# A change to a kernel

A Trainium2 kernel in raw Bass. Each change is traced through the code before it is run; then its result is given, and at the end why.

## The inputs

From the reference program:

~~~python
kernel_name = 'mk_seq_postln_d1_jaxref_r4_6c9aba'
~~~

The reference program's inputs, by name, type and shape:

~~~text
L0_attn_x: float32 [1, 4096, 256]
L0_attn_Wq: float32 [256, 256]
L0_attn_bq: float32 [256]
L0_attn_Wk: float32 [256, 64]
L0_attn_bk: float32 [64]
L0_attn_Wv: float32 [256, 64]
L0_attn_bv: float32 [64]
L0_attn_Wo: float32 [256, 256]
L0_attn_bo: float32 [256]
L0_ffn_W_r: float32 [256, 256]
L0_ffn_W_k: float32 [256, 256]
L0_ffn_W_v: float32 [256, 256]
L0_ffn_mu_r: float32 [256]
L0_ffn_mu_k: float32 [256]
~~~

## The kernel

This version passes the check below. Parts that the changes do not touch are left out, as marked.

~~~python
from contextlib import ExitStack
import concourse.bass as bass
from concourse import mybir
F32 = mybir.dt.float32
BF16 = mybir.dt.bfloat16
ALU = mybir.AluOpType
ACT = mybir.ActivationFunctionType
AX_X = mybir.AxisListType.X
P = 128
HEADS = 16
GROUPS = 4
HPG = HEADS // GROUPS
WINDOW = 128
BLK = 128
SUB = 32
NSUB = BLK // SUB
TILE_KEYS = WINDOW + SUB
SB_BLKS = 4
SB = SB_BLKS * BLK
NTILE = GROUPS * NSUB
TPB = 3
NMAXB = -(-NTILE // TPB)
NSCORE = 2 * GROUPS
PARTS = 3
MPARTS = 2
Q_RUNS = (3, 2, 1)
K_PART = (0, 0, 0, 1, 1, 2)
NREP = sum(Q_RUNS)
VCOL = 32
MASKED = -1e30
X_BO = 3
THREE_BANKS = (1, 2, 3)
EPS = 1e-5
def attention_channel_mix(nc, x_nat, x_feat, w_first, w_rest, out):
    S, D = out.shape[1], out.shape[2]
    DH = D // HEADS
    DKV = GROUPS * DH
    DC = D // P
    NBLK = S // BLK
    NSB = S // SB
    QCH = D // P
    NCH = QCH + 1
    ROWS = NREP * DH
    SCALE = float(DH) ** -0.5
    assert 2 * DKV == P and ROWS == 96 and NBLK % SB_BLKS == 0 and NSB % 2 == 0
    N_COLS = NCH + 2 * DC
    MU_COL = NCH
    assert QCH * 2 == HPG and GROUPS * SUB == BLK
    out_blk = out.rearrange("b (t p) d -> (b t) p d", p=BLK)
    q_dram = nc.dram_tensor("q_parts", [2, SB_BLKS, QCH, PARTS, P, BLK], BF16, kind="Internal").ap()
    k_dram = nc.dram_tensor("k_parts", [PARTS, DKV, S], BF16, kind="Internal").ap()
    HEAD = 2
    SPILLS = 16 * PARTS * QCH
    FEWER = SPILLS - 16 * QCH * (SB_BLKS - HEAD)
    K_STACKS = 16 * NREP
    Q_STACKS = 16 * len(Q_RUNS)
    WINDOW_OPS = 4
    MAX_IN = 16 * MPARTS
    with ExitStack() as ctx:
        def sb(name, shape, dt=F32):
            return ctx.enter_context(nc.sbuf_tensor(name, shape, dt))
        def bank(name, dt=F32):
            return ctx.enter_context(nc.psum_tensor(name, [P, 512], dt))
        def sem(name):
            return ctx.enter_context(nc.semaphore(name))
# ... lines 66 to 68 left out
        first_f = sb("first_f", [P, NSUB, TILE_KEYS])
        first_mask = sb("first_mask", [P, NSUB, TILE_KEYS], BF16)
        first = sb("first", [P, N_COLS + DC * NCH * P])
        small_cols = first[:, 0:N_COLS]
# ... lines 73 to 85 left out
        parts = sb("parts", [P, NCH, PARTS, SB], BF16)
        qs = sb("qs", [P, 2, SB_BLKS, HPG, GROUPS, BLK], BF16)
        ks = sb("ks", [P, 2, GROUPS, WINDOW + SB], BF16)
        vals = sb("vals", [P, 2, SB_BLKS, GROUPS, VCOL])
        q_tiles = sb("q_tiles", [P, 2, NTILE, HPG * SUB], BF16)
        windows = sb("windows", [P, 2, GROUPS, NSUB, TILE_KEYS], BF16)
        neg_max = sb("neg_max", [P, NTILE])
        max_parts = sb("max_parts", [P, NTILE, MPARTS], BF16)
        max_rows = sb("max_rows", [P, 2, SUB], BF16)
        probs = sb("probs", [P, 2, NSCORE, HPG * BLK])
        att_t = sb("att_t", [P, HPG * BLK])
# ... lines 97 to 128 left out
        s_masks = sem("s_masks")
        s_zero = sem("s_zero")
        s_idle = sem("s_idle")
        s_first = sem("s_first")
        s_restw = sem("s_restw")
        s_x = [sem("s_x0"), sem("s_x1")]
        s_xbo = sem("s_xbo")
        s_xt = [sem("s_xt0"), sem("s_xt1")]
        s_proj = sem("s_proj")
        s_pcp = sem("s_pcp")
        s_vtr = sem("s_vtr")
        s_val = sem("s_val")
        s_hi = sem("s_hi")
        s_rest = sem("s_rest")
        s_mid = sem("s_mid")
        s_lo = sem("s_lo")
        s_spill_k = sem("s_spill_k")
        s_spill_q = sem("s_spill_q")
        s_stack = sem("s_stack")
        s_stack0 = sem("s_stack0")
        s_tiles = sem("s_tiles")
        h_x = sem("h_x")
        h_proj = sem("h_proj")
        h_hi = sem("h_hi")
        h_pcp = sem("h_pcp")
        h_rest = sem("h_rest")
        h_mid = sem("h_mid")
        h_lo = sem("h_lo")
        h_spill_k = sem("h_spill_k")
        h_spill_q = sem("h_spill_q")
        h_stack_k = sem("h_stack_k")
        h_stack_q = sem("h_stack_q")
        s_ones = sem("s_ones")
        s_stack_k = sem("s_stack_k")
        s_window = sem("s_window")
        s_window_v = sem("s_window_v")
        s_maxsc = sem("s_maxsc")
        s_max = sem("s_max")
        s_mx = sem("s_mx")
        s_maxrow = sem("s_maxrow")
        s_maxin = sem("s_maxin")
        s_score = sem("s_score")
        s_exp = sem("s_exp")
        s_prob = sem("s_prob")
        s_av = sem("s_av")
        s_att_t = sem("s_att_t")
        s_atr = sem("s_atr")
        s_recip = sem("s_recip")
        s_att = sem("s_att")
        s_ctr = sem("s_ctr")
        s_att_c = sem("s_att_c")
        s_wo_ps = sem("s_wo_ps")
        s_y1 = sem("s_y1")
        s_ln1 = sem("s_ln1")
        s_rstd1 = sem("s_rstd1")
        s_shift1 = sem("s_shift1")
        s_x2 = sem("s_x2")
        s_x2tr = sem("s_x2tr")
        s_x2t = sem("s_x2t")
        s_x2p = sem("s_x2p")
        s_diff = sem("s_diff")
        s_mix = sem("s_mix")
        s_r = sem("s_r")
        s_k = sem("s_k")
        s_tanh = sem("s_tanh")
        s_relu = sem("s_relu")
# ... lines 195 to 203 left out
        def later(t, n):
            return not isinstance(t, int) or t >= n
        def at(j, par, d):
            return (j + d) % SB_BLKS, par ^ ((j + d) // SB_BLKS & 1)
        head = slice(0, HEAD * BLK)
        def cols(s):
            return slice(HEAD * BLK if s == 0 else 0, SB)
        def sliding(par, j, g, n):
            src = ks[0:ROWS, par, g:g + n, j * BLK:j * BLK + TILE_KEYS]
            (lanes, rows), (g_step, _), (k_step, _) = src.ap
            return bass.AP(src.tensor, src.offset,
                           [[lanes, rows], [g_step, n], [k_step * SUB, NSUB], [k_step, TILE_KEYS]])
        def head_bank(m):
            return (gen0, gen1, av_ps)[m]
        def loaded(s, par):
            return s * 8 + 16 - 8 * par
        def scored(t, i):
            if isinstance(t, int) and t == 0:
                return i // 2 + 1
            return t * NSCORE - NSCORE // 2 + i + 1
        def max_bank(t, j, i):
            if j in THREE_BANKS and later(t, 2):
                return (max_ps[0], max_ps[1], proj_ps)[i % 3]
            return max_ps[i % 2]
        LAST = NBLK - 1
        FIN = NBLK - 4
        def value_bank(u):
            return proj_ps if u == LAST else av_ps
        def r_bank(u):
            return max_ps[1] if u >= FIN else gen0
        def k_bank(u):
            return max_ps[0] if u >= FIN else gen0
        block = ctx.enter_context(nc.Block())
        def run(eng, start, step, finish):
            def superblock(s, par, left=2):
                for j in range(SB_BLKS if left else SB_BLKS - 1):
                    step(s, j, par, project=left > 0, coming=left > 1, maxima=left > 0 or j < SB_BLKS - 1,
                         scores=True)
            start()
            superblock(0, 0)
            for s in range(1, NSB - 3):
                superblock(s, s % 2)
            for left in (2, 1, 0):
                superblock(NSB - 1 - left, (NSB - 1 - left) % 2, left)
            finish()
        def behind(t, j, scores, n):
            return later(t, n) and (scores or j - n < SB_BLKS)
        @block.sync
        def _(sp):
            def load_x(s, par):
                if later(s, 2):
                    sp.wait_ge(s_proj, (s - 1) * NCH)
                    sp.nop(nofuse=True)
                sp.dma_start(x_t[:, par, :, cols(s)], x_feat[s][:, :, cols(s)]).then_inc(s_xt[par], 16)
            def load_rows(s, par):
                if later(s, 2):
                    sp.wait_ge(s_xbo, (s - 1) * SB_BLKS)
                    sp.nop(nofuse=True)
                sp.dma_start(x_in[:, par], x_nat[s]).then_inc(s_x[par], 16)
            def spill_q(s, par, m):
                sp.wait_ge(s_lo, s * NCH + m + 2)
                sp.nop(nofuse=True)
                if s == 0:
                    for j in range(HEAD, SB_BLKS):
                        sp.dma_start(q_dram[0, j, m].rearrange("a p t -> p a t"),
                                     parts[:, 1 + m, :, j * BLK:(j + 1) * BLK]).then_inc(s_spill_q, 16)
                else:
                    for a in range(PARTS):
                        sp.dma_start(q_dram[par, :, m, a].rearrange("j p t -> p j t"),
                                     parts[:, 1 + m, a, :].rearrange("p (j t) -> p j t", t=BLK)).then_inc(s_spill_q, 16)
            def spill_k(s):
                sp.wait_ge(s_lo, s * NCH + 1)
                sp.nop(nofuse=True)
                c = cols(s)
                sp.dma_start(k_dram[:, :, bass.ds(s * SB + c.start, SB - c.start)].rearrange("a p t -> p a t"),
                             parts[0:DKV, 0, :, c]).then_inc(s_spill_k, 16)
            def stack_k(s, par):
                sp.wait_ge(s_spill_k, s * 16 + 16)
                if later(s, 2):
                    sp.wait_ge(s_score, scored(s * SB_BLKS - SB_BLKS - 1, NSCORE - 1))
                sp.nop(nofuse=True)
                for r in range(NREP):
                    src = k_dram[K_PART[r]].rearrange("(g d) t -> d g t", d=DH)
                    if not later(s, 1):
                        sp.dma_start(ks[r * DH:(r + 1) * DH, par, :, WINDOW + HEAD * BLK:], src[:, :, HEAD * BLK:SB]).then_inc(s_stack_k, 16)
                    else:
                        sp.dma_start(ks[r * DH:(r + 1) * DH, par],
                                     src[:, :, bass.ds(s * SB - WINDOW, WINDOW + SB)]).then_inc(s_stack_k, 16)
            def stack_q(s, par, blocks, done):
                sp.wait_ge(s_spill_q, s * SPILLS + SPILLS - FEWER)
                if later(s, 2):
                    sp.wait_ge(s_score, scored(s * SB_BLKS - SB_BLKS - 1, NSCORE - 1))
                for i, n in enumerate(Q_RUNS):
                    row = sum(Q_RUNS[:i]) * DH
                    sp.dma_start(qs[row:row + n * DH, par, blocks].rearrange("r j (m x) g t -> r (j m) (x g t)", m=QCH),
                                 q_dram[par, blocks, :, 0:n].rearrange("j m a (d y) t -> (a d) (j m) (y t)", d=DH)
                                 ).then_inc(done, 16)
            def head_spill_k():
                sp.wait_ge(h_lo, 1)
                sp.nop(nofuse=True)
                sp.dma_start(k_dram[:, :, head].rearrange("a p t -> p a t"), parts[0:DKV, 0, :, head]).then_inc(h_spill_k, 16)
            def head_spill_q(m):
                sp.wait_ge(h_lo, m + 2)
                sp.nop(nofuse=True)
                for j in range(HEAD):
                    sp.dma_start(q_dram[0, j, m].rearrange("a p t -> p a t"),
                                 parts[:, 1 + m, :, j * BLK:(j + 1) * BLK]).then_inc(h_spill_q, 16)
            def head_stack_k():
                sp.wait_ge(h_spill_k, 16)
                sp.nop(nofuse=True)
                for r in range(NREP // 2):
                    sp.dma_start(ks[r * DH:(r + 1) * DH, 0, :, WINDOW:WINDOW + HEAD * BLK],
                                 k_dram[K_PART[r], :, head].rearrange("(g d) t -> d g t", d=DH)).then_inc(h_stack_k, 16)
            def max_in(t, j, par):
                sp.wait_ge(s_maxrow, t + 1)
                sp.nop(nofuse=True)
                for a in range(MPARTS):
                    sp.dma_start(qs[ROWS + a:ROWS + a + 1, par, j].rearrange("a h g t -> a (h g t)"),
                                 max_rows[a::MPARTS, j % 2]).then_inc(s_maxin, 16)
            def store(t, buf):
                sp.wait_ge(s_out, t + 1)
                sp.nop(nofuse=True)
                sp.dma_start(out_blk[t], out_t[:, buf]).then_inc(s_store[buf], 16)
            def load_head():
                sp.dma_start(x_t[:, 0, :, head], x_feat[0][:, :, head]).then_inc(h_x, 16)
            def start():
                load_head()
                load_x(0, 0)
                load_x(1, 1)
                sp.dma_start(rest_w[:, :], w_rest).then_inc(s_restw, 16)
                head_spill_k()
                head_spill_q(0)
                head_spill_q(1)
                head_stack_k()
                spill_k(0)
                spill_q(0, 0, 0)
                spill_q(0, 0, 1)
                stack_k(0, 0)
                max_in(0, 0, 0)
                stack_q(0, 0, slice(HEAD, SB_BLKS), s_stack)
                spill_k(1)
            def step(s, j, par, project, coming, maxima, scores):
                t = s * SB_BLKS + j
                if j == 3 and s + 3 < NSB:
                    load_x(s + 3, 1 - par)
                ahead = project and later(s, 1)
                if ahead and j == 0:
                    spill_k(s + 1)
                    spill_q(s + 1, 1 - par, 0)
                    stack_k(s + 1, 1 - par)
                if maxima:
                    max_in(t + 1, *at(j, par, 1))
                if ahead and j == 0:
                    spill_q(s + 1, 1 - par, 1)
                if s == 0 and j == 0:
                    stack_k(1, 1)
                    spill_q(1, 1, 0)
                if s == 0 and j == 1:
                    spill_q(1, 1, 1)
                if project and j == 2:
                    stack_q(s + 1, 1 - par, slice(1, SB_BLKS), s_stack)
                if project and j == 1:
                    stack_q(s + 1, 1 - par, slice(0, 1), s_stack0)
                if coming and j == 3:
                    load_rows(s + 2, par)
                if project and j == 1:
                    if s == 0:
                        load_x(2, 0)
                        load_rows(1, 1)
                if behind(t, j, scores, 5):
                    store(t - 5, (j - 5) % 2)
            def finish():
                for u in range(LAST - 5, NBLK):
                    store(u, u % 2)
                for buf in range(2):
                    sp.wait_ge(s_store[buf], 16 * (NBLK // 2) + 1)
                    sp.nop(nofuse=True)
            run(sp, start, step, finish)
        @block.gpsimd
        def _(pool):
            def x_plus_bo(u):
                s, par, j = u // SB_BLKS, u // SB_BLKS % 2, u % SB_BLKS
                if u >= X_BO:
                    pool.wait_ge(s_y1, u - X_BO + 1)
                if u == 0:
                    pool.wait_ge(s_restw, 16)
                if j == 0:
                    pool.wait_ge(s_x[par], loaded(s, par))
                nc.gpsimd.tensor_tensor(x_bo[:, u % X_BO], x_in[:, par, j], bo_b, ALU.add).then_inc(s_xbo, 1)
            def low_part(s, m):
                pool.wait_ge(s_mid, s * NCH + m + 1)
                c = cols(s)
                nc.gpsimd.tensor_tensor(parts[:, m, 2, c], rest[:, m, c], parts[:, m, 1, c], ALU.subtract).then_inc(s_lo, 1)
            def head_low(m):
                pool.wait_ge(h_mid, m + 1)
                nc.gpsimd.tensor_tensor(parts[:, m, 2, head], rest[:, m, head], parts[:, m, 1, head], ALU.subtract).then_inc(h_lo, 1)
            def mask(t, i, buf):
                pool.wait_ge(s_exp, scored(t, i))
                pool.nop(nofuse=True)
                v = probs[:, buf, i].rearrange("p (h q) -> p h q", q=BLK)
                sign = 1 if i % 2 else -1
                nc.gpsimd.affine_select(out=v, in_=v, compare_op=ALU.is_ge if i % 2 else ALU.is_gt, fill=0.0,
                                        base=0, pattern=[[0, HPG], [sign, BLK]],
                                        channel_multiplier=-sign).then_inc(s_prob, 1)
            def rstd(u, var, mv, out_, shift, ready, done, shifted):
                pool.wait_ge(ready, u * 3 + 3)
                nc.gpsimd.tensor_tensor(out_[:, :], var[:, :], minus_half[:, :], ALU.pow).then_inc(done, 1)
                pool.wait_ge(done, u + 1)
                nc.gpsimd.tensor_scalar(shift[:, :], mv[:, 0:1], out_[:, 0:1], -1.0, ALU.mult,
                                        ALU.mult).then_inc(shifted, 1)
            def first_rstd(u):
                rstd(u, var1, mv1, rstd1, shift1, s_ln1, s_rstd1, s_shift1)
            def second_rstd(u):
                b = u % 2
                rstd(u, var2[b], mv2[b], rstd2[b], shift2[b], s_ln2, s_rstd2, s_shift2)
            def difference(u):
                pool.wait_ge(s_x2t, u + 1)
                if u:
                    pool.wait_ge(s_mix, u * 4)
                if u and u % SB_BLKS == 0:
                    pool.wait_ge(s_x2p, u // SB_BLKS)
                k0 = u % SB_BLKS * BLK
                nc.gpsimd.tensor_tensor(diff[:, :, :], x2_t[:, :, k0 + 1:k0 + 1 + BLK], x2_t[:, :, k0:k0 + BLK],
                                        ALU.subtract).then_inc(s_diff, 1)
            def constants():
# ... lines 429 to 434 left out
                pool.wait_ge(s_ident, 1)
                nc.gpsimd.affine_select(out=edge_f[ROWS:P, 0], in_=edge_f[ROWS:P, 0], compare_op=ALU.is_gt, fill=MASKED,
                                        base=0, pattern=[[1, SUB]], channel_multiplier=-1).then_inc(s_const, 1)
                nc.gpsimd.affine_select(out=edge_f[ROWS:P, 1], in_=edge_f[ROWS:P, 1], compare_op=ALU.is_ge, fill=MASKED,
                                        base=0, pattern=[[-1, SUB]], channel_multiplier=1).then_inc(s_const, 1)
                pool.wait_ge(s_const, 5)
                nc.gpsimd.memset(first_f[:, :, :], 0.0).then_inc(s_const, 1)
                pool.wait_ge(s_const, 6)
                nc.gpsimd.affine_select(out=first_f[:, :, :], in_=first_f[:, :, :], compare_op=ALU.is_ge, fill=MASKED,
                                        base=-WINDOW, pattern=[[SUB, NSUB], [1, TILE_KEYS]],
                                        channel_multiplier=0).then_inc(s_const, 1)
            def ones(par):
                if par:
                    pool.wait_ge(s_lo, NCH)
                else:
                    pool.wait_ge(h_lo, NCH)
                nc.gpsimd.memset(ks[ROWS:P, par], 1.0).then_inc(s_ones, 1)
                pool.wait_ge(s_ones, par + 1)
            def start():
                constants()
                head_low(0)
                head_low(1)
                head_low(2)
                ones(0)
                low_part(0, 0)
                low_part(0, 1)
                low_part(0, 2)
                ones(1)
                low_part(1, 0)
            def step(s, j, par, project, coming, maxima, scores):
                t = s * SB_BLKS + j
                ahead = project and later(s, 1)
# ... lines 467 to 526 left out
        def _(act):
            def high_part(s, m, ps=None):
                act.wait_ge(s_proj, s * NCH + m + 1)
                if later(s, 1):
                    if m:
                        act.wait_ge(s_spill_q, s * SPILLS - FEWER)
                        if s == 1:
                            act.wait_ge(h_spill_q, 16 * QCH * HEAD)
                    else:
                        act.wait_ge(s_spill_k, s * 16)
                        if s == 1:
                            act.wait_ge(h_spill_k, 16)
                c = cols(s)
                nc.scalar.activation(parts[:, m, 0, c], (ps or proj_ps)[:, c], ACT.Identity,
                                     bias=small_cols[:, m:m + 1]).then_inc(s_hi, 1)
                if m == 0:
                    if later(s, 1):
                        act.wait_ge(s_vtr, s)
                    nc.scalar.activation(kv_proj[:, c], (ps or proj_ps)[:, c], ACT.Identity,
                                         bias=small_cols[:, 0:1]).then_inc(s_pcp, 1)
            def middle_part(s, m):
                act.wait_ge(s_rest, s * NCH + m + 1)
                c = cols(s)
                nc.scalar.copy(parts[:, m, 1, c], rest[:, m, c]).then_inc(s_mid, 1)
            def head_high(m):
                if m == 0:
                    act.wait_ge(s_first, 16)
                act.wait_ge(h_proj, m + 1)
                nc.scalar.activation(parts[:, m, 0, head], head_bank(m)[:, head], ACT.Identity,
                                     bias=small_cols[:, m:m + 1]).then_inc(h_hi, 1)
                if m == 0:
                    nc.scalar.activation(kv_proj[:, head], head_bank(m)[:, head], ACT.Identity,
                                         bias=small_cols[:, 0:1]).then_inc(h_pcp, 1)
            def head_middle(m):
                act.wait_ge(h_rest, m + 1)
                nc.scalar.copy(parts[:, m, 1, head], rest[:, m, head]).then_inc(h_mid, 1)
            def exps(t, i, buf):
                act.wait_ge(s_score, scored(t, i))
                if i <= 1 and later(t, 2):
                    act.wait_ge(s_av, t - 1)
                nc.scalar.activation(probs[:, buf, i], score_ps[i % 2][:, :], ACT.Exp, scale=SCALE).then_inc(s_exp, 1)
            def window_copy(t, s, j, par, half):
                if half == 0:
                    if t == 0:
                        act.wait_ge(s_zero, 1)
                        act.wait_ge(h_stack_k, K_STACKS)
                    elif t == HEAD or j == 0:
                        act.wait_ge(s_stack_k, s * K_STACKS + K_STACKS)
                    if later(t, 2):
                        act.wait_ge(s_maxsc, (t - 1) * NMAXB)
                g, n = GROUPS // WINDOW_OPS * half, GROUPS // WINDOW_OPS
                nc.scalar.copy(windows[0:ROWS, j % 2, g:g + n], sliding(par, j, g, n)).then_inc(s_window, 1)
            def att_t_copy(u):
                act.wait_ge(s_av, u + 1)
                nc.scalar.copy(att_t[:, :], value_bank(u)[:, :]).then_inc(s_att_t, 1)
            def att_c_copy(u):
                act.wait_ge(s_ctr, u + 1)
                nc.scalar.copy(att_c[:, :, :],
                               value_bank(u)[:, 0:D].rearrange("p (c q) -> p c q", q=BLK)).then_inc(s_att_c, 1)
            def first_norm(u):
                act.wait_ge(s_shift1, u + 1)
                if u >= 3:
                    act.wait_ge(s_x2tr, u - 2)
                    act.wait_ge(s_y2, u - 2)
                nc.scalar.activation(x2[:, u % 3], y1[:, :], ACT.Identity, bias=shift1[:, 0:1],
                                     scale=rstd1[:, 0:1]).then_inc(s_x2, 1)
            def x2_t_copy(u):
                act.wait_ge(s_x2tr, u + 1)
                if u >= SB_BLKS:
                    act.wait_ge(s_mix, (u - 2) * 4)
                k0 = 1 + u % SB_BLKS * BLK
                nc.scalar.copy(x2_t[:, :, k0:k0 + BLK],
                               gen1[:, 0:DC * BLK].rearrange("p (c q) -> p c q", q=BLK)).then_inc(s_x2t, 1)
            def tanh(u):
                act.wait_ge(s_r, u + 1)
                if u >= FIN:
                    act.wait_ge(s_gated, u)
                nc.scalar.activation(tanh_r[:, :], r_bank(u)[:, 0:D], ACT.Tanh, scale=0.5).then_inc(s_tanh, 1)
            def relu(u):
                act.wait_ge(s_k, u + 1)
                nc.scalar.activation(relu_k[:, :, :], k_bank(u)[:, 0:DC * BLK].rearrange("p (c q) -> p c q", q=BLK),
                                     ACT.Relu).then_inc(s_relu, 1)
            def square(u):
                act.wait_ge(s_relu, u + 1)
                nc.scalar.activation(act_k[:, :, :], relu_k[:, :, :], ACT.Square).then_inc(s_act_k, 1)
            def second_norm(u):
                act.wait_ge(s_shift2, u + 1)
                if u >= 2:
                    act.wait_ge(s_store[u % 2], 16 * (u // 2) + 1)
                nc.scalar.activation(out_t[:, u % 2], y2[u % 2][:, :], ACT.Identity, bias=shift2[u % 2][:, 0:1],
                                     scale=rstd2[u % 2][:, 0:1]).then_inc(s_out, 1)
            def head_stack_k():
                act.wait_ge(h_spill_k, 16)
                for r in range(NREP // 2, NREP):
                    act.dma_start(ks[r * DH:(r + 1) * DH, 0, :, WINDOW:WINDOW + HEAD * BLK],
                                  k_dram[K_PART[r], :, head].rearrange("(g d) t -> d g t", d=DH)).then_inc(h_stack_k, 16)
            def head_stack_q():
                act.wait_ge(h_spill_q, 16 * QCH * HEAD)
                for i, n in enumerate(Q_RUNS):
                    row = sum(Q_RUNS[:i]) * DH
                    act.dma_start(qs[row:row + n * DH, 0, 0:HEAD].rearrange("r j (m x) g t -> r (j m) (x g t)", m=QCH),
                                  q_dram[0, 0:HEAD, :, 0:n].rearrange("j m a (d y) t -> (a d) (j m) (y t)", d=DH)
                                  ).then_inc(h_stack_q, 16)
            def first_rows():
                act.dma_start(x_in[:, 0], x_nat[0]).then_inc(s_x[0], 16)
            def loads():
                act.dma_start(first[:, :], w_first).then_inc(s_first, 16)
                act.wait_ge(s_const, 1)
                nc.scalar.activation(warm[:, :], minus_half[:, :], ACT.Exp)
            def start():
                loads()
                head_high(0)
                head_high(1)
                head_middle(0)
                head_high(2)
                head_middle(1)
                head_middle(2)
                high_part(0, 0, proj_ps)
                high_part(0, 1, max_ps[0])
                middle_part(0, 0)
                head_stack_k()
                head_stack_q()
                high_part(0, 2, max_ps[1])
                middle_part(0, 1)
                middle_part(0, 2)
                window_copy(0, 0, 0, 0, 0)
                window_copy(0, 0, 0, 0, 1)
                high_part(1, 0, gen0)
                high_part(1, 1, gen1)
                window_copy(1, 0, 1, 0, 0)
                window_copy(1, 0, 1, 0, 1)
                first_rows()
                middle_part(1, 0)
            def step(s, j, par, project, coming, maxima, scores):
                t = s * SB_BLKS + j
                ahead = project and later(s, 1)
                f1, f2, f3, f5 = (behind(t, j, scores, n) for n in (1, 2, 3, 5))
                more = maxima and (project or j < SB_BLKS - 2)
                s2 = s if j < SB_BLKS - 2 else s + 1
                j2, p2 = at(j, par, 2)
                if ahead and j == 0:
                    middle_part(s + 1, 1)
                if more:
                    window_copy(t + 2, s2, j2, p2, 0)
                if coming and j == 3:
                    high_part(s + 2, 0)
                if scores and t:
                    exps(t, 0, j % 2)
                if scores:
                    exps(t, 1, j % 2)
                if scores and t:
                    exps(t, 2, j % 2)
                if scores:
                    exps(t, 3, j % 2)
                if more:
                    window_copy(t + 2, s2, j2, p2, 1)
                    window_copy(t + 2, s2, j2, p2, 2)
                if f1:
                    att_t_copy(t - 1)
                if f2:
                    first_norm(t - 2)
                if scores and t:
                    exps(t, 4, j % 2)
                if f3:
                    tanh(t - 3)
                if scores:
                    exps(t, 5, j % 2)
                if coming and j == 3:
                    middle_part(s + 2, 0)
                if more:
                    window_copy(t + 2, s2, j2, p2, 3)
                if f5:
                    second_norm(t - 5)
                if ahead and j == 0:
                    high_part(s + 1, 2)
                if scores and t:
                    exps(t, 6, j % 2)
                if coming and j == 3:
                    high_part(s + 2, 1)
                if f3:
                    relu(t - 3)
                    square(t - 3)
                if scores:
                    exps(t, 7, j % 2)
                if f2:
                    x2_t_copy(t - 2)
                if ahead and j == 0:
                    middle_part(s + 1, 2)
                if f1:
                    att_c_copy(t - 1)
                if s == 0 and j == 0:
                    high_part(1, 2, av_ps)
                    middle_part(1, 1)
                    middle_part(1, 2)
            def finish():
                exps(LAST, 0, LAST % 2)
                exps(LAST, 1, LAST % 2)
                first_norm(LAST - 2)
                exps(LAST, 2, LAST % 2)
                att_t_copy(LAST - 1)
                exps(LAST, 3, LAST % 2)
# ... lines 728 to 759 left out
        def _(dve):
            def rest_part(s, m, ps=None):
                dve.wait_ge(s_hi, s * NCH + m + 1)
                if m == 0:
                    dve.wait_ge(s_pcp, s + 1)
                if later(s, 1):
                    dve.wait_ge(s_lo, s * NCH - NCH + m + 1)
                c = cols(s)
                nc.vector.scalar_tensor_tensor(out=rest[:, m, c], in0=(ps or proj_ps)[:, c],
                                               scalar=small_cols[:, m:m + 1], in1=parts[:, m, 0, c],
                                               op0=ALU.add, op1=ALU.subtract).then_inc(s_rest, 1)
            def head_rest(m):
                dve.wait_ge(h_hi, m + 1)
                if m == 0:
                    dve.wait_ge(h_pcp, 1)
                nc.vector.scalar_tensor_tensor(out=rest[:, m, head], in0=head_bank(m)[:, head],
                                               scalar=small_cols[:, m:m + 1], in1=parts[:, m, 0, head],
                                               op0=ALU.add, op1=ALU.subtract).then_inc(h_rest, 1)
            def val_copy(s, par):
                dve.wait_ge(s_vtr, s + 1)
                if later(s, 2):
                    dve.wait_ge(s_av, s * SB_BLKS - 3)
                nc.vector.tensor_copy(vals[:, par, :, :, 0:DH],
                                      proj_ps[:, 0:SB].rearrange("p (j x g d) -> p j x g d", x=2, g=GROUPS, d=DH)[:, :, 1]
                                      ).then_inc(s_val, 1)
            def tile_q(t, s, j, par):
                if t == 0:
                    dve.wait_ge(h_stack_q, Q_STACKS)
                elif j == 0:
                    dve.wait_ge(s_stack0, s * Q_STACKS)
                elif j == (HEAD if s == 0 else 1):
                    dve.wait_ge(s_stack, s * Q_STACKS + Q_STACKS)
                nc.vector.tensor_copy(q_tiles[0:ROWS, j % 2].rearrange("r n (h q) -> r n h q", q=SUB),
                                      qs[0:ROWS, par, j].rearrange("r h g (n q) -> r (g n) h q", q=SUB)
                                      ).then_inc(s_tiles, 1)
            def tile_max(t, j, i):
                n = min(TPB, NTILE - TPB * i)
                dve.wait_ge(s_maxsc, t * NMAXB + i + 1)
                nc.vector.tensor_reduce(neg_max[:, TPB * i:TPB * i + n],
                                        max_bank(t, j, i)[:, 0:n * TILE_KEYS].rearrange("p (n k) -> p n k", k=TILE_KEYS),
                                        AX_X, ALU.max, negate=True).then_inc(s_max, 1)
            def turn_max(t, j):
                dve.wait_ge(s_max, t * NMAXB + NMAXB)
                nc.vector.tensor_copy(max_parts[:, :, 0], neg_max[:, :]).then_inc(s_mx, 1)
                dve.wait_ge(s_mx, t * 2 + 1)
                nc.vector.tensor_tensor(max_parts[:, :, 1], neg_max[:, :], max_parts[:, :, 0], ALU.subtract).then_inc(s_mx, 1)
                dve.wait_ge(s_mx, t * 2 + 2)
                if later(t, 2):
                    dve.wait_ge(s_maxin, t * MAX_IN - MAX_IN)
                nc.vector.transpose(max_rows[:, j % 2], max_parts[:, :, :].rearrange("p n a -> p (n a)")).then_inc(s_maxrow, 1)
            def moments(u, y, y_done, stats, mv, var, done):
                dve.wait_ge(y_done, u + 1)
                nc.vector.bn_stats(stats[:, :], y[:, :]).then_inc(done, 1)
                dve.wait_ge(done, u * 3 + 1)
                dve.nop(nofuse=True)
                nc.vector.bn_aggr(mv[:, :], stats[:, :]).then_inc(done, 1)
                dve.wait_ge(done, u * 3 + 2)
                nc.vector.tensor_scalar(var[:, :], mv[:, 1:2], EPS, None, ALU.add).then_inc(done, 1)
            def token_before(u):
                if u and u % SB_BLKS == 0:
                    dve.wait_ge(s_x2t, u)
                    nc.vector.tensor_copy(x2_t[:, :, 0:1], x2_t[:, :, SB:SB + 1]).then_inc(s_x2p, 1)
            def mixed(u, w):
                dve.wait_ge(s_diff, u + 1)
                if u:
                    dve.wait_ge(s_k if w else s_r, u)
                k0 = u % SB_BLKS * BLK
                for c in range(DC):
                    nc.vector.scalar_tensor_tensor(
                        out=mix[:, w, c], in0=diff[:, c],
                        scalar=small_cols[:, MU_COL + w * DC + c:MU_COL + w * DC + c + 1],
                        in1=x2_t[:, c, k0:k0 + BLK], op0=ALU.mult, op1=ALU.add).then_inc(s_mix, 1)
            def gate(u):
                dve.wait_ge(s_v, u + 1)
                dve.wait_ge(s_tanh, u + 1)
                nc.vector.scalar_tensor_tensor(out=gated[:, :], in0=tanh_r[:, :], scalar=1.0,
                                               in1=gen0[:, 0:D], op0=ALU.add, op1=ALU.mult).then_inc(s_gated, 1)
            def second_residual(u):
                dve.wait_ge(s_gated, u + 1)
                dve.wait_ge(s_x2, u + 1)
                if u >= 2:
                    dve.wait_ge(s_out, u - 1)
                nc.vector.scalar_tensor_tensor(out=y2[u % 2][:, :], in0=gated[:, :], scalar=0.5,
                                               in1=x2[:, u % 3], op0=ALU.mult, op1=ALU.add).then_inc(s_y2, 1)
                moments(u, y2[u % 2], s_y2, stats2, mv2[u % 2], var2[u % 2], s_ln2)
            def normalise(u):
                dve.wait_ge(s_atr, u + 1)
                acc = value_bank(u)[:, :].rearrange("p (h g v) -> p h g v", h=HPG, v=VCOL)
                rc = recip[:, :].rearrange("p (h g v) -> p h g v", h=HPG, v=1)
                nc.vector.reciprocal(rc, acc[:, :, :, DH:DH + 1]).then_inc(s_recip, 1)
                dve.wait_ge(s_recip, u + 1)
                if u:
                    dve.wait_ge(s_ctr, u)
                nc.vector.tensor_tensor(att[:, :].rearrange("p (g h v) -> p h g v", g=GROUPS, v=DH),
                                        acc[:, :, :, 0:DH], rc.to_broadcast([P, HPG, GROUPS, DH]),
                                        ALU.mult).then_inc(s_att, 1)
            def first_residual(u):
                dve.wait_ge(s_wo_ps, u + 1)
                dve.wait_ge(s_xbo, u + 1)
                if u:
                    dve.wait_ge(s_x2, u)
                nc.vector.tensor_tensor(y1[:, :], gen1[:, 0:D], x_bo[:, u % X_BO],
                                        ALU.add).then_inc(s_y1, 1)
                moments(u, y1, s_y1, stats1, mv1, var1, s_ln1)
            def constants():
                nc.vector.memset(idle_rows[:, :], 0.0).then_inc(s_idle, 1)
                nc.vector.memset(windows[ROWS:P].rearrange("r b g n k -> r (b g n) k")[:, :, SUB:WINDOW], 0.0).then_inc(s_masks, 1)
                nc.vector.memset(ks[0:ROWS, 0, :, 0:WINDOW], 0.0).then_inc(s_zero, 1)
                dve.wait_ge(s_ident, 1)
                nc.vector.tensor_copy(ident_b[:, :], ident[:, :]).then_inc(s_masks, 1)
# ... lines 870 to 879 left out
            def fills():
                nc.vector.memset(vals[:, :, :, :, DH:DH + 1], 1.0).then_inc(s_zero, 1)
                nc.vector.memset(vals[:, :, :, :, DH + 1:], 0.0).then_inc(s_zero, 1)
                nc.vector.memset(x2_t[:, :, 0:1], 0.0).then_inc(s_zero, 1)
                for buf in range(2):
                    nc.vector.memset(out_t[:, buf, 0:1], 0.0).then_inc(s_store[buf], 1)
            def mask_copy():
                dve.wait_ge(s_const, 7)
                nc.vector.tensor_copy(first_mask[:, :, :], first_f[:, :, :]).then_inc(s_masks, 1)
            def window_half(t):
                dve.wait_ge(h_stack_k, K_STACKS)
                g = GROUPS // 2
                nc.vector.tensor_copy(windows[0:ROWS, t, g:], sliding(0, t, g, GROUPS - g)).then_inc(s_window_v, 1)
            def start():
                constants()
# ... lines 895 to 914 left out
                rest_part(1, 0, gen0)
            def step(s, j, par, project, coming, maxima, scores):
                t = s * SB_BLKS + j
                ahead = project and later(s, 1)
# ... lines 919 to 984 left out
            run(dve, start, step, finish)
        @block.tensor
        def _(pe):
            def head_chunk(m):
                if m == 0:
                    pe.wait_ge(s_first, 16)
                    pe.wait_ge(h_x, 16)
                for c in range(DC):
                    ins = nc.tensor.matmul(head_bank(m)[:, head], wqkv[:, c, m * P:(m + 1) * P], x_t[:, 0, c, head],
                                           start=(c == 0), stop=(c == DC - 1))
                ins.then_inc(h_proj, 1)
            def project_chunk(s, m, par, ps=None):
                if m == 0:
# ... lines 998 to 1000 left out
                    if later(s, 2):
                        pe.wait_ge(s_max, (s - 1) * SB_BLKS * NMAXB)
                elif ps is None:
                    pe.wait_ge(s_rest, s * NCH + m)
                    if m == 1:
                        pe.wait_ge(s_pcp, s + 1)
                    if m == 2 and later(s, 2):
                        pe.wait_ge(s_max, ((s - 1) * SB_BLKS + 2) * NMAXB)
                if s == 1:
                    pe.wait_ge(h_rest, m + 1)
                q = cols(s)
                for c in range(DC):
                    ins = nc.tensor.matmul((ps or proj_ps)[:, q], wqkv[:, c, m * P:(m + 1) * P], x_t[:, par, c, q],
                                           start=(c == 0), stop=(c == DC - 1))
                ins.then_inc(s_proj, 1)
            def v_turn(s):
                pe.wait_ge(s_pcp, s + 1)
                if s == 0:
                    pe.wait_ge(s_ident, 1)
                    pe.wait_ge(h_pcp, 1)
                if s == 1:
                    pe.wait_ge(s_val, 1)
                else:
                    pe.wait_ge(s_rest, s * NCH + (NCH if later(s, 1) else 1))
                if later(s, 2):
                    pe.wait_ge(s_max, ((s - 1) * SB_BLKS + 3) * NMAXB)
                for b in range(SB_BLKS):
                    ins = nc.tensor.transpose(proj_ps[:, b * BLK:(b + 1) * BLK],
                                              kv_proj[:, b * BLK:(b + 1) * BLK], ident[:, :])
                ins.then_inc(s_vtr, 1)
            def max_scores(t, j, par, i, s=0, project=False):
                if t == 0 and i == 0:
                    pe.wait_ge(s_zero, 4)
                    pe.wait_ge(s_masks, 9)
                if i == 0:
                    pe.wait_ge(s_tiles, t + 1)
                    if not later(t, 2):
                        pe.wait_ge(s_window, (t + 1) * WINDOW_OPS // 2)
                        pe.wait_ge(s_window_v, t + 1)
                    else:
                        pe.wait_ge(s_window, (t + 1) * WINDOW_OPS - WINDOW_OPS)
                    if later(t, 1):
                        pe.wait_ge(s_max, t * NMAXB - 1)
                elif i == 1:
                    if later(t, 1):
                        pe.wait_ge(s_max, t * NMAXB)
                elif j in THREE_BANKS and later(t, 2):
                    if i == 2:
                        if project and later(s, 1) and j == 1:
                            pe.wait_ge(s_rest, s * NCH + NCH + 2)
                        elif project and later(s, 1) and j == 2:
                            pe.wait_ge(s_rest, s * NCH + 2 * NCH)
                        else:
                            pe.wait_ge(s_val, s + 2 if project else s + 1)
                    elif i > 2:
                        pe.wait_ge(s_max, t * NMAXB + i - 2)
                elif i >= 2:
                    pe.wait_ge(s_max, t * NMAXB + i - 1)
                tiles = range(TPB * i, min(TPB * (i + 1), NTILE))
                out_ps = max_bank(t, j, i)[:, 0:len(tiles) * TILE_KEYS]
                for k, tile in enumerate(tiles):
                    g, n = tile // NSUB, tile % NSUB
                    dst = out_ps[:, k * TILE_KEYS:(k + 1) * TILE_KEYS]
                    if not later(t, 1):
                        nc.tensor.matmul(dst, ident_b[:, :], first_mask[:, n], start=(k == 0), stop=False,
                                         skip_group_check=True)
                    ins = nc.tensor.matmul(dst, q_tiles[:, j % 2, tile], windows[:, j % 2, g, n],
                                           start=(k == 0 and later(t, 1)), stop=(k == len(tiles) - 1), skip_group_check=True)
                ins.then_inc(s_maxsc, 1)
            def score(t, j, par, i):
                g = i // 2
                if t == 0 and i == 1:
                    pe.wait_ge(s_ones, 2)
                if i == 0 or (i == 1 and not later(t, 1)):
                    pe.wait_ge(s_maxin, t * MAX_IN + MAX_IN)
                if later(t, 1):
                    pe.wait_ge(s_exp, scored(t, i) - 2)
                elif i > 1:
                    pe.wait_ge(s_exp, scored(t, i) - 1)
                k0 = j * BLK + (WINDOW if i % 2 else 0)
                nc.tensor.matmul(score_ps[i % 2][:, :].rearrange("p (h q) -> p h q", q=BLK),
                                 ks[0:ROWS + MPARTS, par, g, k0:k0 + BLK], qs[0:ROWS + MPARTS, par, j, :, g, :],
                                 start=True, stop=True).then_inc(s_score, 1)
            def values(t, j, par, half):
                if t == LAST:
                    pe.wait_ge(s_prob, scored(t, NSCORE - 2 + half))
                elif half == 0:
                    pe.wait_ge(s_prob, scored(t, NSCORE - 1))
                    if later(t, 1):
                        pe.wait_ge(s_att_c, t)
                if t == 0:
                    pe.wait_ge(s_rest, 2 * NCH)
                jk, pk = at(j, par, half - 1)
                if half or later(t, 1):
                    for g in range(GROUPS):
                        ins = nc.tensor.matmul(value_bank(t)[g * VCOL:(g + 1) * VCOL, :], vals[:, pk, jk, g, :],
                                               probs[:, j % 2, 2 * g + half], start=(half == 0 or not later(t, 1)),
                                               stop=(half == 1), skip_group_check=True)
                if half:
                    ins.then_inc(s_av, 1)
            def keep_running(out_ps, n):
                pe.wait_ge(s_idle, 1)
                for _ in range(n):
                    nc.tensor.matmul(out_ps[:, :], idle_rows[:, 0:P], idle_rows[:, :], start=True, stop=True)
            def second_product(u):
                pe.wait_ge(s_act_k, u + 1)
                if u >= FIN:
                    pe.wait_ge(s_gated, u)
                for c in range(DC):
                    ins = nc.tensor.matmul(gen0[:, 0:D], act_k[:, c], w_t[:, 2, c], start=(c == 0),
                                           stop=(c == DC - 1))
                ins.then_inc(s_v, 1)
            def turn_x2(u):
                pe.wait_ge(s_x2, u + 1)
                for c in range(DC):
                    ins = nc.tensor.transpose(gen1[:, c * BLK:(c + 1) * BLK], x2[:, u % 3, c * P:(c + 1) * P],
                                              ident[:, :])
                ins.then_inc(s_x2tr, 1)
            def turn_back(u):
                pe.wait_ge(s_att_t, u + 1)
                for h in range(HPG):
                    ins = nc.tensor.transpose(value_bank(u)[:, h * P:(h + 1) * P], att_t[:, h * BLK:(h + 1) * BLK],
                                              ident[:, :])
                ins.then_inc(s_atr, 1)
            def turn_attention(u):
                pe.wait_ge(s_att, u + 1)
                for c in range(DC):
                    ins = nc.tensor.transpose(value_bank(u)[:, c * BLK:(c + 1) * BLK], att[:, c * P:(c + 1) * P],
                                              ident[:, :])
                ins.then_inc(s_ctr, 1)
            def r_product(u):
                if u >= FIN:
                    pe.wait_ge(s_mix, u * 4 + 4)
                    pe.wait_ge(s_max, NBLK * NMAXB)
                    pe.wait_ge(s_tanh, u)
                else:
# ... lines 1137 to 1143 left out
            def k_product(u):
                if u >= FIN:
                    pe.wait_ge(s_mix, u * 4 + 2)
                    pe.wait_ge(s_max, NBLK * NMAXB)
                    pe.wait_ge(s_relu, u)
                else:
# ... lines 1150 to 1156 left out
            def output_product(u):
                if u == 0:
                    pe.wait_ge(s_restw, 16)
                pe.wait_ge(s_att_c, u + 1)
                if u:
                    pe.wait_ge(s_x2t, u)
                for c in range(DC):
                    ins = nc.tensor.matmul(gen1[:, 0:D], att_c[:, c], wo[:, c], start=(c == 0),
                                           stop=(c == DC - 1))
                ins.then_inc(s_wo_ps, 1)
            def start():
# ... lines 1168 to 1185 left out
                v_turn(1)
            def step(s, j, par, project, coming, maxima, scores):
                t = s * SB_BLKS + j
                ahead = project and later(s, 1)
# ... lines 1190 to 1283 left out
def _columns(a, n):
    return a.reshape(n, P).T
def kernel(**inputs):
# ... lines 1287 to 1289 left out
    def given(name):
        return np.asarray(inputs[name])
    x = given("L0_attn_x")
    B, S, D = x.shape
    DH = D // HEADS
    NSB, DC = B * S // SB, D // P
    x_nat = x.reshape(NSB, SB_BLKS, P, D).transpose(0, 2, 1, 3)
    x_feat = x.reshape(NSB, SB, DC, P).transpose(0, 3, 2, 1)
    def by_lane(a):
        return a.reshape(a.shape[:-1] + (GROUPS, 2, 2, DH)).swapaxes(-4, -3).swapaxes(-3, -1).reshape(a.shape)
# ... lines 1300 to 1310 left out
    for name, a in (("x_nat", x_nat), ("x_feat", x_feat), ("w_first", w_first), ("w_rest", w_rest)):
        arrays[name] = np.ascontiguousarray(a)
        args.append(nc.dram_tensor(name, a.shape, mybir.dt.from_np(a.dtype), kind="ExternalInput").ap())
    args.append(nc.dram_tensor("out_0", x.shape, F32, kind="ExternalOutput").ap())
# ... lines 1315 to 1318 left out
~~~

## The check

Each version is built for the chip and then run in the instruction-level simulator with its race detector on. The run must end, and the outputs must be finite and agree with the reference within bounds. A version can fail by a data race, a semaphore race, a deadlock, NaN or inf, wrong values, a read of memory that it has not written, or a refusal by the build. The simulator fills memory that was never written with NaN and refuses most reads of bytes that still belong to an earlier tile.

## Change 1, to the kernel above

~~~diff
--- before.py
+++ after.py
@@ -161,6 +161,7 @@
         s_ones = sem("s_ones")
         s_stack_k = sem("s_stack_k")
         s_window = sem("s_window")
+        s_window_d = [sem(f"s_window_d{i}") for i in range(2)]
         s_window_v = sem("s_window_v")
         s_maxsc = sem("s_maxsc")
         s_max = sem("s_max")
@@ -320,6 +321,17 @@
                 for a in range(MPARTS):
                     sp.dma_start(qs[ROWS + a:ROWS + a + 1, par, j].rearrange("a h g t -> a (h g t)"),
                                  max_rows[a::MPARTS, j % 2]).then_inc(s_maxin, 16)
+            def window_load(t, s, j, par):
+                if t == HEAD or j == 0:
+                    sp.wait_ge(s_stack_k, s * K_STACKS + K_STACKS)
+                sp.wait_ge(s_maxsc, (t - 1) * NMAXB)
+                sp.nop(nofuse=True)
+                for g in range(GROUPS):
+                    src = ks[0:ROWS, par, g, j * BLK:j * BLK + TILE_KEYS]
+                    (lanes, rows), (k_step, _) = src.ap
+                    sp.dma_start(windows[0:ROWS, j % 2, g],
+                                 bass.AP(src.tensor, src.offset, [[lanes, rows], [k_step * SUB, NSUB], [k_step, TILE_KEYS]])
+                                 ).then_inc(s_window_d[t % 2], 16)
             def store(t, buf):
                 sp.wait_ge(s_out, t + 1)
                 sp.nop(nofuse=True)
@@ -347,6 +359,8 @@
                 if j == 3 and s + 3 < NSB:
                     load_x(s + 3, 1 - par)
                 ahead = project and later(s, 1)
+                if maxima and (project or j < SB_BLKS - 2):
+                    window_load(t + 2, s if j < SB_BLKS - 2 else s + 1, *at(j, par, 2))
                 if ahead and j == 0:
                     spill_k(s + 1)
                     spill_q(s + 1, 1 - par, 0)
@@ -566,14 +580,9 @@
                     act.wait_ge(s_av, t - 1)
                 nc.scalar.activation(probs[:, buf, i], score_ps[i % 2][:, :], ACT.Exp, scale=SCALE).then_inc(s_exp, 1)
             def window_copy(t, s, j, par, half):
-                if half == 0:
-                    if t == 0:
-                        act.wait_ge(s_zero, 1)
-                        act.wait_ge(h_stack_k, K_STACKS)
-                    elif t == HEAD or j == 0:
-                        act.wait_ge(s_stack_k, s * K_STACKS + K_STACKS)
-                    if later(t, 2):
-                        act.wait_ge(s_maxsc, (t - 1) * NMAXB)
+                if half == 0 and t == 0:
+                    act.wait_ge(s_zero, 1)
+                    act.wait_ge(h_stack_k, K_STACKS)
                 g, n = GROUPS // WINDOW_OPS * half, GROUPS // WINDOW_OPS
                 nc.scalar.copy(windows[0:ROWS, j % 2, g:g + n], sliding(par, j, g, n)).then_inc(s_window, 1)
             def att_t_copy(u):
@@ -661,13 +670,8 @@
                 t = s * SB_BLKS + j
                 ahead = project and later(s, 1)
                 f1, f2, f3, f5 = (behind(t, j, scores, n) for n in (1, 2, 3, 5))
-                more = maxima and (project or j < SB_BLKS - 2)
-                s2 = s if j < SB_BLKS - 2 else s + 1
-                j2, p2 = at(j, par, 2)
                 if ahead and j == 0:
                     middle_part(s + 1, 1)
-                if more:
-                    window_copy(t + 2, s2, j2, p2, 0)
                 if coming and j == 3:
                     high_part(s + 2, 0)
                 if scores and t:
@@ -678,9 +682,6 @@
                     exps(t, 2, j % 2)
                 if scores:
                     exps(t, 3, j % 2)
-                if more:
-                    window_copy(t + 2, s2, j2, p2, 1)
-                    window_copy(t + 2, s2, j2, p2, 2)
                 if f1:
                     att_t_copy(t - 1)
                 if f2:
@@ -693,8 +694,6 @@
                     exps(t, 5, j % 2)
                 if coming and j == 3:
                     middle_part(s + 2, 0)
-                if more:
-                    window_copy(t + 2, s2, j2, p2, 3)
                 if f5:
                     second_norm(t - 5)
                 if ahead and j == 0:
@@ -1038,7 +1037,7 @@
                         pe.wait_ge(s_window, (t + 1) * WINDOW_OPS // 2)
                         pe.wait_ge(s_window_v, t + 1)
                     else:
-                        pe.wait_ge(s_window, (t + 1) * WINDOW_OPS - WINDOW_OPS)
+                        pe.wait_ge(s_window_d[t % 2], t // 2 * 16 * GROUPS)
                     if later(t, 1):
                         pe.wait_ge(s_max, t * NMAXB - 1)
                 elif i == 1:
~~~

### Trace

1. The diff, in order.
- Semaphores: `s_window_d`, two of them, by parity of t.
- sync: new `window_load(t, s, j, par)`, four DMAs from `ks[0:ROWS, par, g]` to `windows[0:ROWS, j % 2, g]`, each adding 16 to `s_window_d[t % 2]`.
- sync `step`: the call for t + 2, ahead of `spill_k`, `stack_k` and `max_in`.
- ACT `window_copy`: only the t == 0 waits stay; the waits on `s_stack_k` and `s_maxsc` go.
- ACT `step`: the four `window_copy` calls for t + 2 go, with `more`, `s2`, `j2`, `p2`.
- PE `max_scores`: for t >= 2 the wait is `s_window_d[t % 2] >= t // 2 * 16 * GROUPS`.

2. Operands. `src = ks[0:ROWS, par, g, ...]` drops two integer dims, so two entries unpack; `sliding` unpacks three with `g:g + n` kept. The source is [row, 96], [32, 4], [1, 160], and the destination 96 x 4 x 160, both bf16. Dim 0 alone steps partitions, and the later steps stay in the row. Largest column: j = 3 gives 384 + 96 + 160 = 640, exactly WINDOW + SB. Repeated source elements are a broadcast-like read, and each destination element is named once. SP DMA from SBUF to SBUF needs no cast here. Per DMA there are 96 x 4 = 384 runs of 320 bytes, far under the descriptor limit. The operands are legal.

3. Are all blocks loaded? The sync condition equals the old `more`. Step 0 loads t = 2 (s 0, j 2, par 0), step 1 loads t = 3, and step 2 loads t = 4 with s + 1 = 1, j 0, par 1. In the last superblock `project` is false, so only j = 0 and 1 load, giving j 2 and 3, the latter LAST. Blocks 0 and 1 still come from ACT `start` plus `window_half`. `s_window` reaches 2 and then 4, matching `(t + 1) * 4 // 2`. Every block is covered.

4. Counts. One block adds 4 x 16 = 64. At t = 2 the wait is 64 on d0, at t = 3 it is 64 on d1, at t = 4 it is 128 on d0. Could t = 4 increments help the wait at t = 2? `window_load(4)` first waits `s_maxsc >= 3 * 6 = 18`, which needs the maximum matmuls of block 2, issued after PE's wait. Each wait sees its full total with no later DMA in flight on that semaphore, which is the Trainium skill's DMA page rule against a shared count. No semaphore race here.

5. Are the `ks` bytes landed for t = 2? It reads columns 256..640 of `ks[.., 0]` (256 + 96 + 160 = 512 at most). Columns 384 up come from `stack_k(0, 0)`, waited by `s_stack_k >= 96`. Columns 256..384 come from the `h_stack_k` DMAs, half of them from ACT, and SP does not wait for that semaphore. `s_maxsc >= 6` covers it: PE's block 0 waited `s_window >= 2`, which ACT raised after `act.wait_ge(h_stack_k, K_STACKS)`. That suspicion closes transitively.

6. A middle trip: at step (s, 2), `window_load(4s + 4, s + 1, 0, ...)` waits `s_stack_k >= (s + 1) * 96 + 96`. `stack_k(s + 1)` was issued on the same queue at step (s, 0), or for s = 0 by `stack_k(1, 1)` at step 0. `stack_k(s + 2)` comes a superblock later, so no other increments can meet this wait. At step 0, the wait of 96 precedes the issue of `stack_k(1, 1)`.

7. Overwriting `windows`. Slot j % 2 was last read by block t - 2. The wait `(t - 1) * NMAXB` is the count after block t - 2: for t = 2, 6; for t = 3, 12. The earlier ACT and DVE writes of slots 0 and 1 are before those matmuls through `s_window` and `s_window_v`. Rows 96 up, with the masks, are untouched by the DMA.

8. Overwriting `ks`. `stack_k(s)` for s >= 2 waits for the last score of block 4s - 5, the last block of superblock s - 2. That score follows `s_maxin`, `s_maxrow`, `s_max` and `s_maxsc` of the block, and its maximum matmuls followed PE's full `s_window_d` wait. The DMA reads have thus finished. The Pool memset of `ks[ROWS:P]` touches other partitions.

9. Can SP block for ever? At step t `window_load(t + 2)` waits `s_maxsc >= (t + 1) * 6`. `max_in(t)`, already passed by SP (in `start` for t = 0), waited `s_maxrow >= t + 1`, which needed those six increments through `tile_max` and `turn_max`. So that wait is already met. The `s_stack_k` wait depends only on DMAs already issued. On the consumer side, `max_scores(t + 3)` needs the load from SP step t + 1, which precedes `max_in(t + 2)`. Is that too late behind `load_rows`, `store` or the spills? Those wait for work of step t or neighbouring steps, and `score(t + 2)` already needs the later `max_in(t + 2)`. The PE `step` order is left out, but the shown dependencies make no cycle.

10. What did PE lose with the `s_window` wait? It proved ACT progress. ACT reads of PSUM have their own guards: `score_ps` by `s_exp`; `proj_ps` by `s_rest` (after `s_hi`) and `s_pcp`; the value bank by `s_att_t` and `s_att_c`; gen1 by `s_x2t`; gen0 before `second_product` by `s_act_k`. At the start, `high_part(0, 1, max_ps[0])` and `high_part(0, 2, max_ps[1])` precede the retained `window_copy(0, ...)` on ACT's in-order queue. `high_part(1, 2, av_ps)` is covered by `s_rest >= 2 * NCH` in `values`. The `else` branches of `r_product` and `k_product` are left out; no guess is made.

11. What did ACT lose with `s_maxsc` and `s_stack_k`? Its writes: `probs` is guarded by `s_av`, `parts` by `s_spill_q` and `s_spill_k`, `kv_proj` by `s_vtr`, `x2` by `s_x2tr` and `s_y2`, `x2_t` by `s_mix`, `out_t` by `s_store`. `att_t` follows PE's chain `s_att_c` to `values` to `s_av`. None rests on a removed wait in the printed lines. The removed locals have no remaining use in the printed ACT `step`.

12. Weighing. No printed line leaves an access unordered, a count short or a cycle. The riskiest new access is the DMA read of `ks` columns 256..384 for block 2, without its own wait on `h_stack_k`; `sp.wait_ge(s_maxsc, (t - 1) * NMAXB)` closes it through PE and ACT. The forecast is that the version passes, with small doubt from the left-out lines.

Verdict before the run: it passes the check (chance of passing: 88 in 100).

### Result

The version passed the check.

## Why change 1 passed

A near version failed with a semaphore race:

~~~text
SemaphoreRace: SP (I-128) increments semaphore 139:s_window_d from 64 to 80 and is not ordered after PE (I-5558)'s wait for it >= 64, which can be met by SP (I-105) (incremented it to 16), SP (I-106) (incremented it to 32), SP (I-107) (incremented it to 48), SP (I-108) (incremented it to 64) and also by SP (I-106) (incremented it to 32), SP (I-107) (incremented it to 48), SP (I-108) (incremented it to 64) and this update: on hardware the wait may pass after either.
~~~

From that version to this one:

~~~diff
--- before.py
+++ after.py
@@ -162,5 +162,5 @@
         s_stack_k = sem("s_stack_k")
         s_window = sem("s_window")
-        s_window_d = sem("s_window_d")
+        s_window_d = [sem(f"s_window_d{i}") for i in range(2)]
         s_window_v = sem("s_window_v")
         s_maxsc = sem("s_maxsc")
@@ -332,5 +332,5 @@
                     sp.dma_start(windows[0:ROWS, j % 2, g],
                                  bass.AP(src.tensor, src.offset, [[lanes, rows], [k_step * SUB, NSUB], [k_step, TILE_KEYS]])
-                                 ).then_inc(s_window_d, 16)
+                                 ).then_inc(s_window_d[t % 2], 16)
             def store(t, buf):
                 sp.wait_ge(s_out, t + 1)
@@ -1038,5 +1038,5 @@
                         pe.wait_ge(s_window_v, t + 1)
                     else:
-                        pe.wait_ge(s_window_d, (t - 1) * 16 * GROUPS)
+                        pe.wait_ge(s_window_d[t % 2], t // 2 * 16 * GROUPS)
                     if later(t, 1):
                         pe.wait_ge(s_max, t * NMAXB - 1)
~~~

The weak place is PE's wait for block 2. Four DMAs of 16 bring `s_window_d[0]` to 64. `window_load(3)` waits only for `s_maxsc >= 2 * 6 = 12`, the maxima of blocks 0 and 1, so its DMAs can land before PE has passed block 2's wait.

The near version put both blocks on one semaphore. Its message names exactly that: SP I-128 raises it from 64 to 80 and is not ordered after PE I-5558's wait for 64. That wait can be met by 16 from each of I-105 to I-108, or by I-106 to I-108 plus the later update. The wait would then pass with one group of block 2 not landed.

`.then_inc(s_window_d[t % 2], 16)` sends block 3 to the other semaphore. The next user of `s_window_d[0]` is block 4, whose load first waits for `s_maxsc >= 3 * 6 = 18`. Those counts include block 2's maximum matmuls, which PE issues after its wait. The totals fit: `t // 2 * 16 * GROUPS` is 64, 64 and 128 for t = 2, 3 and 4.

The message reports the ambiguous wait, and the Trainium skill's DMA page states the rule that avoids it: one semaphore per in-flight slot, because a later DMA's early engine completions can fill the count.

The trace in hindsight. The forecast was right. Step 4 decided it: it asked whether block 4's increments could help block 2's wait, and closed that with `s_maxsc >= 18`.

Step 5 is false where it says block 2 "reads columns 256..640"; its own sum, 256 + 96 + 160 = 512, is the true end. The ordering it then finds for columns 256 to 384 and 384 up still holds.

Steps 9 and 10 met left-out lines: the PE `step` order and the `else` branches of `r_product` and `k_product`. The pass settles those doubts for the simulator only; a chip was not run.

To carry over. When copies into two alternating buffers move from an engine to DMAs, check whether the next buffer's load can start before the consumer passes its wait for the current one. If it can, and it is not ordered after the current load's increments either, the two must not count on one semaphore unless that wait takes the total of both.
